# Conditioned transformer block: masked quadratic attention and routed expert feed-forward

A Trainium2 kernel in raw Bass, and a series of changes to it. Each change is traced through the code, then its result is given.

The kernel works through `UNITS` groups of four 128-token tiles: gpsimd, vector, scalar and tensor engines normalise, project, form masked squared scores and add the residual, while the sync engine stores results to `out` and to the DRAM tensor `rows`. Three modulation rows reach every partition by way of the DRAM tensor `modrow`, whose fourth row goes into `rows`. After the units, a softmax over experts and a search for one threshold per expert yield `idx`, the `CAP` token rows that each expert takes. Gpsimd gathers those rows by indirect DMA, the tensor engine runs two matmul layers per piece with a gelu between them on the scalar engine, and gpsimd scatters the results into `out` with an add. All order between engines comes from counted semaphores, and the eight banks of `ps` are reused from phase to phase.

## The inputs

The reference program's inputs, by name, type and shape:

~~~text
L0_attn_hidden_states: float32 [16, 256, 128]
L0_attn_Wq: float32 [256, 128]
L0_attn_Wk: float32 [256, 128]
L0_attn_Wv: float32 [128, 128]
L0_attn_Wo: float32 [128, 128]
L0_ffn_Ws: float32 [128, 8]
L0_ffn_bs: float32 [8]
L0_ffn_W1: float32 [8, 128, 512]
L0_ffn_b1: float32 [8, 512]
L0_ffn_W2: float32 [8, 512, 128]
L0_ffn_b2: float32 [8, 128]
L0_c: float32 [16, 128]
L0_wmod: float32 [128, 768]
~~~

## The kernel

This version passes the check below. Parts that the changes do not touch are left out, as marked.

~~~python
import concourse.bass as bass
from concourse import mybir
from contextlib import ExitStack
def adaln_block_kernel(
    nc: bass.Bass,
    x: bass.AP,
    wqk: bass.AP,
    wv: bass.AP,
    wo: bass.AP,
    ws: bass.AP,
    bs: bass.AP,
    w1: bass.AP,
    b1: bass.AP,
    w2: bass.AP,
    b2: bass.AP,
    c: bass.AP,
    wmod: bass.AP,
    out: bass.AP,
):
    fp32 = mybir.dt.float32
    bf16 = mybir.dt.bfloat16
    fp16 = mybir.dt.float16
    i32 = mybir.dt.int32
    u32 = mybir.dt.uint32
    ALU = mybir.AluOpType
    ACT = mybir.ActivationFunctionType
    AX = mybir.AxisListType
    P = 128
    NTOK, D = x.shape
    NB = c.shape[0]
    SEQ = NTOK // NB
    NT = NTOK // P
    HD = 8
    PAIRS = D // HD // 2
    FD = 16
    UT = 4
    UTOK = UT * P
    UNITS = NT // UT
    BK = 64
    NE = ws.shape[1]
    F = w1.shape[2]
    FC = F // P
    CAP = NTOK // NE
    CT = CAP // P
    EPS_LN = 1e-5
    EPS_DEN = 2e-12
    ROW = 2 * D + NE
    NC = 8
    NXG = 5
    NOB = 3
    PIECES = [(e, 0, CT) for e in range(NE - 1)] + [(NE - 1, 0, 2), (NE - 1, 2, CT)]
    LATE = NXG + 1
    NACT = 1024
    SHIFTS = [27, 24, 21, 18, 15, 12, 9, 6, 3, 0]
    COL0, COL3, COL1 = 0, 256, 320
    WH = 260
    W2 = 132
    rows = nc.dram_tensor("token_rows", (NTOK, ROW), fp32).ap()
    modrow = nc.dram_tensor("mod_rows", (4, NB * D), fp32).ap()
    ctx = ExitStack()
    with ctx:
        def sb(name, shape, dt):
            return ctx.enter_context(nc.sbuf_tensor(name, shape, dt))
        def sem(name):
            return ctx.enter_context(nc.semaphore(name))
        xall = sb("xall", [P, NT, D], fp32)
        b1_sb = sb("b1_sb", [P, NE, FC], fp32)
        b2_sb = sb("b2_sb", [P, NE, D], fp32)
        bs_sb = sb("bs_sb", [P, NE], fp32)
        ws_sb = sb("ws_sb", [P, NE], fp32)
        wqk_sb = sb("wqk_sb", [P, 4, P], fp32)
        wv_sb = sb("wv_sb", [P, 2, PAIRS * HD], fp32)
        wo_sb = sb("wo_sb", [P, D], fp32)
        ident = sb("ident", [P, P], fp32)
        ones_f = sb("ones_f", [P, P], fp32)
        mask = sb("mask", [P, 2, BK], fp32)
        half_neg = sb("half_neg", [P, UT], fp32)
        modb = sb("modb", [P, 3, NB, D], fp32)
        ga_sb, cb_sb, sb_sb = (modb[:, n, :, :] for n in range(3))
        ca_t = sb("ca_t", [P, NB], fp32)
        sa_t = sb("sa_t", [P, NB], fp32)
        c_t = sb("c_t", [P, NB], fp32)
        stats1 = sb("stats1", [P, UT, 6], fp32)
        mom1 = [sb(f"mom1_{p}", [P, UT, 2], fp32) for p in range(2)]
        vare1 = sb("vare1", [P, UT], fp32)
        rstd1 = [sb(f"rstd1_{p}", [P, UT], fp32) for p in range(2)]
# ... lines 87 to 90 left out
        HALF = 2 * 16 * UTOK // 2
# ... lines 92 to 96 left out
        def small(n):
            at = taken[0]
            taken[0] += n * D
            v = area_f[0:NB, at:at + n * D]
            return v if n == 1 else v.rearrange("b (n d) -> b n d", n=n)
        c_sb, c_exp, c_den, c_sig, c_silu = (small(1) for _ in range(5))
        mod_sb, g_sign, g_mag, modout = small(6), small(2), small(2), small(4)
        iota_i = area_f[:, taken[0]:taken[0] + CT + CAP].bitcast(i32)
        own2 = area_f[:, taken[0] + CT + CAP:taken[0] + CT + CAP + P].rearrange("p (h e c) -> p h e c", h=2, e=NE)
# ... lines 106 to 116 left out
        at += FC * CAP
        x_t = [area_f[:, at + n * CAP:at + (n + 1) * CAP] for n in range(2)]
        at += 2 * CAP
        o_b = area_f[:, at:at + CT * D].rearrange("p (j d) -> p j d", j=CT)
# ... lines 121 to 131 left out
        eps_at = sb("eps_at", [P, 2], fp32)
        y_t = [sb(f"y_t{b}", [P, SEQ // 32, 2, 32], fp32) for b in range(2)]
        y_s = sb("y_s", [P, 2 * SEQ // 32, 32], fp32)
        rec = sb("rec", [P, 2 * SEQ // 32, 2], fp32)
        y_n = sb("y_n", [P, 2 * SEQ // 32, 2, HD], fp32)
        y_d = [sb(f"y_d{b}", [P, SEQ], fp32) for b in range(2)]
        gated = sb("gated", [P, 2, D], fp32)
        x1 = [sb(f"x1_{b}", [P, 2, D], fp32) for b in range(2)]
        stats2 = sb("stats2", [P, 2, 6], fp32)
        mom2 = sb("mom2", [P, 2, 2], fp32)
        vare2 = sb("vare2", [P, 2], fp32)
        rstd2 = sb("rstd2", [P, 2], fp32)
        xn2 = sb("xn2", [P, 2, D], fp32)
        h2c = sb("h2c", [P, 2, D], fp32)
        h2 = [sb(f"h2_{b}", [P, 2, D], fp32) for b in range(2)]
        y_n2 = y_n[:, :, :, :].rearrange("p g a d -> p (g a d)").rearrange("p (t d) -> p t d", t=2)
        h2_t = sb("h2_t", [P, SEQ], fp32)
        lg = sb("lg", [P, NE, NT], fp32)
        mx = sb("mx", [P, NT], fp32)
        sh = sb("sh", [P, NE, NT], fp32)
        ex = sb("ex", [P, NE, NT], fp32)
        sm = sb("sm", [P, NT], fp32)
        rsm = sb("rsm", [P, NT], fp32)
        pr = sb("pr", [P, NE, NT], fp32)
        pr_te = sb("pr_te", [P, NT, NE], fp32)
        cnt = sb("cnt", [P, 1], fp16)
        cnt_s = sb("cnt_s", [P, 1], fp16)
# ... lines 159 to 186 left out
        ps = ctx.enter_context(nc.psum_tensor("ps", [P, 8, 512], fp32))
        B_F2, B_PV, B_FR, B_PO = 4, 5, 6, 7
        T_BANK = 0
        SLOT_BANK = [6, 0, 1, 2, 3, 7, 4, 5]
# ... lines 191 to 194 left out
        s_wf = sem("ffn_weights_loaded")
        s_c = sem("cond_loaded")
        s_k0 = sem("consts_zeroed")
        s_const = sem("consts_ready")
        s_vz = sem("v_zeroed")
        s_vinit = sem("v_ones_ready")
        s_mod = [sem(f"mod_step{n}") for n in range(13)]
        s_modst = sem("mod_rows_stored")
        s_bc = sem("mod_broadcast")
        s_gbrow = sem("gb_rows_stored")
        s_st1 = sem("ln1_stats")
        s_mo1 = sem("ln1_moments")
        s_ve1 = sem("ln1_var_eps")
        s_rs1 = sem("ln1_rstd")
        s_xn1 = sem("xn1_ready")
        s_htp = sem("h_t_psum")
        s_ht = sem("h_t_ready")
        s_qp = sem("q_psum")
        s_kp = sem("k_psum")
# ... lines 214 to 233 left out
        s_x1o = [sem(f"x1_stored{b}") for b in range(2)]
        s_st2 = sem("ln2_stats")
        s_mo2 = sem("ln2_moments")
        s_ve2 = sem("ln2_var_eps")
        s_rs2 = sem("ln2_rstd")
        s_xn2 = sem("xn2_ready")
        s_h2c = sem("h2_scaled")
        s_h2 = sem("h2_ready")
        s_x1l = sem("last_x1_ready")
        s_h2cl = sem("last_h2_scaled")
        s_h2l = sem("last_h2_ready")
        s_xc1 = sem("x_centred")
        s_h2o = [sem(f"h2_stored{b}") for b in range(2)]
        s_h2p = sem("h2_t_psum")
        s_h2t = sem("h2_t_ready")
        s_lgp = sem("logits_psum")
        s_lg = sem("logits_ready")
        s_cb = sem("routing_consts_ready")
        s_ci = sem("iota_ready")
# ... lines 253 to 257 left out
        s_pr = sem("probs_ready")
        s_pte = sem("probs_by_token")
        s_pro = sem("probs_stored")
        s_ptp = sem("probs_by_candidate_psum")
        s_rep = [sem(f"probs_repeated_{n}") for n in ("first", "second")]
# ... lines 263 to 298 left out
        NX = 3
        def wait(eng, s, v):
            if isinstance(v, int) and v <= 0:
                return
            eng.wait_ge(s, v)
        def units(eng, unit):
            unit(0, 0, True, False)
            unit(1, 1, False, False)
            with eng.Fori(0, (UNITS - 4) // 2) as it:
                for par in (0, 1):
                    unit(it * 2 + (2 + par), par, False, False)
            unit(UNITS - 2, 0, False, False)
            unit(UNITS - 1, 1, False, True)
        s_turn = sem("turn")
        def alone(eng):
            eng.sem_inc(s_turn, 1)
        block = ctx.enter_context(nc.Block(no_gpsimd_drain=True))
        @block.sync
        def _(eng):
            eng.dma_start(c_sb[:, :], c).then_inc(s_c, 16)
            for bb in range(2):
                eng.sem_inc(s_x1o[bb], 16)
                eng.sem_inc(s_h2o[bb], 16)
            xv = x.rearrange("(t p) d -> p t d", p=P)
            eng.dma_start(wmod_sb, wmod).then_inc(s_mod[10], 16)
            eng.dma_start(wqk_sb[:, :, :], wqk.rearrange("p (g m) -> p g m", g=4)).then_inc(s_wa, 16)
            eng.dma_start(wv_sb[:, :, :], wv.rearrange("p (a m) -> p a m", a=2)).then_inc(s_wa, 16)
            eng.dma_start(xall[:, UT:2 * UT, :], xv[:, UT:2 * UT, :]).then_inc(s_x1t, 16)
            eng.dma_start(wo_sb[:, :], wo).then_inc(s_wb, 16)
            eng.dma_start(ws_sb[:, :], ws).then_inc(s_wb, 16)
            eng.dma_start(bs_sb[:, :], bs.unsqueeze(0).broadcast_to([P, NE])).then_inc(s_wb, 16)
            eng.wait_ge(s_x, 16)
            for n in range(NX - 1):
                t0, t1 = (2 * UT + k * (NT - 2 * UT) // (NX - 1) for k in (n, n + 1))
                eng.dma_start(xall[:, t0:t1, :], xv[:, t0:t1, :]).then_inc(s_x, 16)
            eng.wait_ge(s_mod[9], 1)
            for n in range(4):
                eng.dma_start(modrow[n, :].rearrange("(b d) -> b d", b=NB), modout[:, n, :])\
                   .then_inc(s_modst, 16)
            eng.wait_ge(s_modst, 64)
            for n, t in enumerate((ga_sb, cb_sb, sb_sb)):
                eng.dma_start(t[:, :, :].rearrange("p b d -> p (b d)"),
                              modrow[n, :].unsqueeze(0).broadcast_to([P, NB * D])).then_inc(s_bc, 16)
            def store_x1(v, bb, last=False):
                if last:
                    eng.wait_ge(s_x1l, 1)
                else:
                    eng.wait_ge(s_x1, 2 * v + bb + 2)
                eng.dma_start(out[bass.ds((v * 2 + bb) * SEQ, SEQ), :].rearrange("(t p) d -> p t d", p=P),
                              x1[bb][:, :, :]).then_inc(s_x1o[bb], 16)
            def store_h2(v, bb, last=False):
                if last:
                    eng.wait_ge(s_h2l, 1)
                else:
                    eng.wait_ge(s_h2, 2 * v + bb + 1)
                eng.dma_start(rows[bass.ds((v * 2 + bb) * SEQ, SEQ), 0:D].rearrange("(t p) d -> p t d", p=P),
                              h2[bb][:, :, :]).then_inc(s_h2o[bb], 16)
            def store_gate(v, bb):
                b = v * 2 + bb
                eng.dma_start(rows[bass.ds(b * SEQ, SEQ), D:2 * D],
                              modrow[3, bass.ds(b * D, D)].unsqueeze(0).broadcast_to([SEQ, D])).then_inc(s_gbrow, 16)
            def unit(u, par, first, last):
                if not first:
                    for bb in range(2):
                        store_x1(u - 1, bb)
                        store_h2(u - 1, bb)
                    for bb in range(2):
                        store_gate(u - 1, bb)
            units(eng, unit)
            for bb in range(2):
                store_gate(UNITS - 1, bb)
            for bb in range(2):
                store_x1(UNITS - 1, bb, bb == 1)
                store_h2(UNITS - 1, bb, bb == 1)
            eng.dma_start(w1_sb, w1.rearrange("e p f -> p e f")).then_inc(s_wf, 16)
            for e in range(NE):
                eng.dma_start(w2_sb[:, e, :, :], w2[e, :, :].rearrange("(k p) d -> p k d", p=P)).then_inc(s_wf, 16)
        @block.gpsimd
        def _(eng):
            eng.sem_inc(s_x1, 1)
            eng.sem_inc(s_h2c, 1)
            nc.gpsimd.iota(head_i[:, :], pattern=[[0, 1]], base=0, channel_multiplier=1).then_inc(s_hi, 1)
            nc.gpsimd.memset(ident[:, :], 0.0).then_inc(s_k0, 1)
            nc.gpsimd.memset(ones_f[:, :], 1.0)
            nc.gpsimd.memset(mask[:, :, :], 1.0).then_inc(s_k0, 1)
            for p in range(2):
                nc.gpsimd.memset(wgt[p][:, :, 0, SEQ:SEQ + 3], 1.0)
                nc.gpsimd.memset(wgt[p][:, :, 1, SEQ:SEQ + 1], 0.0)
                nc.gpsimd.memset(wgt[p][:, :, 1, SEQ + 1:SEQ + 3], 1.0)
                nc.gpsimd.memset(wgt2[p][:, :, :, 2 * BK:2 * BK + 2], 0.0)
                nc.gpsimd.memset(wgt2[p][:, :, :, 2 * BK + 2:2 * BK + 3], 1.0)
# ... lines 390 to 396 left out
            eng.dma_start(b2_sb[:, :, :].rearrange("p e d -> p (e d)"),
                          b2.rearrange("e d -> (e d)").unsqueeze(0).broadcast_to([P, NE * D])).then_inc(s_bias, 16)
            def routing_constants():
                nc.gpsimd.memset(own2[:, :, :, :], 1.0)
                nc.gpsimd.memset(blk32[:, :], 1.0)
                nc.gpsimd.memset(upto[:, :], 1.0)
                nc.gpsimd.memset(after[:, :], 1.0)
                nc.gpsimd.memset(sel[:, :], 0.0)
                nc.gpsimd.memset(pick[:, :, :, 0:1], 0.0)
                nc.gpsimd.memset(pick_t[:, :, P - 1:P], 1.0).then_inc(s_cb, 1)
                eng.wait_ge(s_cb, 1)
                nc.gpsimd.affine_select(out=own2[:, :, :, :], in_=own2[:, :, :, :], compare_op=ALU.is_ge, fill=0.0,
                                        base=0, pattern=[[-NE * NC, 2], [-NC, NE], [0, NC]], channel_multiplier=1)
                nc.gpsimd.affine_select(out=blk32[:, :], in_=blk32[:, :], compare_op=ALU.is_ge, fill=0.0, base=0,
                                        pattern=[[-32, 4], [0, 32]], channel_multiplier=1)
                nc.gpsimd.affine_select(out=upto[:, :], in_=upto[:, :], compare_op=ALU.is_ge, fill=0.0, base=0,
                                        pattern=[[1, P]], channel_multiplier=-1)
                nc.gpsimd.affine_select(out=after[:, :], in_=after[:, :], compare_op=ALU.is_gt, fill=0.0, base=0,
                                        pattern=[[-1, P]], channel_multiplier=1)
                nc.gpsimd.affine_select(out=sel[:, :], in_=sel[:, :], compare_op=ALU.not_equal, fill=1.0, base=0,
                                        pattern=[[-NC, NE]], channel_multiplier=1)
                nc.gpsimd.iota(part_i[:, :], pattern=[[0, 1]], base=0, channel_multiplier=1)
                nc.gpsimd.iota(iota_i[:, 0:CT], pattern=[[P, CT]], base=0, channel_multiplier=1)
                nc.gpsimd.iota(iota_i[:, CT:CT + CAP], pattern=[[1, CAP]], base=0, channel_multiplier=0).then_inc(s_ci, 1)
                eng.wait_ge(s_ci, 1)
                nc.gpsimd.affine_select(out=own2[:, :, :, :], in_=own2[:, :, :, :], compare_op=ALU.is_ge, fill=0.0,
                                        base=NC - 1, pattern=[[NE * NC, 2], [NC, NE], [0, NC]], channel_multiplier=-1)
                nc.gpsimd.affine_select(out=blk32[:, :], in_=blk32[:, :], compare_op=ALU.is_ge, fill=0.0, base=31,
                                        pattern=[[32, 4], [0, 32]], channel_multiplier=-1)
                nc.gpsimd.tensor_copy(slot[:, :], iota_i[:, 0:CT])
                nc.gpsimd.tensor_copy(slot_i[:, :], iota_i[:, CT:CT + CAP]).then_inc(s_ci, 1)
                eng.wait_ge(s_ci, 2)
                nc.gpsimd.tensor_tensor(own[:, :].rearrange("p (e c) -> p e c", e=NE), own2[:, 0, :, :], own2[:, 1, :, :],
                                        ALU.add)
                nc.gpsimd.tensor_tensor(fold[:, :], ident[:, 0:P // 2], ident[:, P // 2:P], ALU.add).then_inc(s_ci, 1)
                eng.wait_ge(s_ci, 3)
                nc.gpsimd.tensor_scalar(fold_s[:, :], fold[:, :], -0.5, None, ALU.mult)
                nc.gpsimd.affine_select(out=before32[:, :], in_=blk32[:, :], compare_op=ALU.is_gt, fill=0.0, base=0,
                                        pattern=[[1, P]], channel_multiplier=-1).then_inc(s_cb, 1)
# ... lines 436 to 442 left out
            def rstd1_of(n, par):
                rstd(n, s_mo1, s_ve1, s_rs1, mom1[par], vare1[:, :], rstd1[par][:, :])
            def rstd2_of(v, bb):
                rstd(2 * v + bb, s_mo2, s_ve2, s_rs2, mom2, vare2[:, :], rstd2[:, :])
            def residual_add(v, bb):
                eng.wait_ge(s_x1o[bb], 16 * v + 16)
                eng.wait_ge(s_ga, 2 * v + bb + 1)
                t0 = v * UT + 2 * bb
                nc.gpsimd.tensor_tensor(x1[bb][:, :, :], gated[:, :, :], xall[:, bass.ds(t0, 2), :], ALU.add)\
                    .then_inc(s_x1, 1)
            def modulate2(v, bb):
                eng.wait_ge(s_h2o[bb], 16 * v + 16)
                n = 2 * v + bb
                eng.wait_ge(s_xn2, n + 1)
                b = v * 2 + bb
                nc.gpsimd.tensor_tensor(h2c[:, :, :], xn2[:, :, :],
                                        cb_sb[:, bass.ds(b, 1), :].broadcast_to([P, 2, D]), ALU.mult).then_inc(s_h2c, 1)
                eng.wait_ge(s_h2c, n + 2)
                nc.gpsimd.tensor_tensor(h2[bb][:, :, :], h2c[:, :, :],
                                        sb_sb[:, bass.ds(b, 1), :].broadcast_to([P, 2, D]), ALU.add).then_inc(s_h2, 1)
            def normalise1(u, par):
                eng.wait_ge(s_rs1, u + 1)
                wait(eng, s_htp, u)
                per_token = lambda t: t.unsqueeze(2).broadcast_to([P, UT, D])
                nc.gpsimd.tensor_tensor(xc1[:, :, :], xall[:, bass.ds(u * UT, UT), :], per_token(mom1[par][:, :, 0]),
                                        ALU.subtract).then_inc(s_xc1, 1)
                eng.wait_ge(s_xc1, u)
                k = nc.gpsimd.tensor_tensor(xn1[:, :, :], xc1[:, :, :], per_token(rstd1[par][:, :]), ALU.mult)
                k.then_inc(s_xn1, 1)
            rstd1_of(0, 0)
            rstd1_of(1, 1)
            def unit(u, par, first, last):
                v = u - 1
                if not last:
                    normalise1(u + 1, 1 - par)
                if first:
                    routing_constants()
                    eng.wait_ge(s_bc, 48)
                    eng.wait_ge(s_x, 16 * NX)
                if not first:
                    residual_add(v, 0)
                    rstd2_of(v, 0)
                    residual_add(v, 1)
                    modulate2(v, 0)
                    rstd2_of(v, 1)
                    modulate2(v, 1)
                if not (isinstance(u, int) and u >= UNITS - 2):
                    rstd1_of(u + 2, par)
            units(eng, unit)
            v = UNITS - 1
            residual_add(v, 0)
            rstd2_of(v, 0)
            modulate2(v, 0)
            rstd2_of(v, 1)
            def gather(e, j0=0, j1=CT):
                if j0 == 0 and e >= NXG:
                    eng.wait_ge(s_o, CT * (e - NXG + 1))
                for j in range(j0, j1):
                    if j == j0 and (e or j):
                        eng.wait_ge(s_idx, e + 1)
                    eng.indirect_dma_start(out=xg[e % NXG][:, j, :], out_offset=None, in_=rows[:, :],
                                           in_offset=bass.IndirectOffsetOnAxis(ap=idx[:, e, j:j + 1].bitcast(u32), axis=0))\
                       .then_inc(s_xh[j // 2] if e == NE - 1 else s_xg[e % NXG], 16)
            def scatter(e):
                if e:
                    eng.wait_ge(s_sc, 16 * CT * e)
                for j in range(CT):
                    eng.wait_ge(s_o, CT * e + j + 1)
                    eng.indirect_dma_start(out=out[:, :],
                                           out_offset=bass.IndirectOffsetOnAxis(ap=idx[:, e, j:j + 1].bitcast(u32), axis=0),
                                           in_=o_sb[e % NOB][:, j, :], in_offset=None, compute_op=ALU.add)\
                       .then_inc(s_sc, 16)
            eng.wait_ge(s_idx0, 1)
            for bb in range(2):
                eng.wait_ge(s_x1o[bb], 16 * UNITS + 16)
                eng.wait_ge(s_h2o[bb], 16 * UNITS + 16)
            eng.wait_ge(s_gbrow, 16 * 2 * UNITS)
            eng.wait_ge(s_pro, 16)
            gather(0, 0, 1)
            gather(0, 1, CT)
            for e in range(1, NXG):
                gather(e)
            scatter(0)
            gather(5, 0, 2)
            scatter(1)
            gather(5, 2, 4)
# ... lines 529 to 540 left out
        def _(eng):
# ... lines 542 to 545 left out
            for p in range(2):
                k = nc.scalar.activation(v_bd[p][:, :, :, :].rearrange("p j r d -> p (j r d)")
                                         .rearrange("p (a b) -> p a b", b=P),
                                         ones_f[:, :].unsqueeze(1).broadcast_to([P, 16, P]), ACT.Copy, scale=0.0)
            k.then_inc(s_vz, 1)
            def q_copy(u, g, par):
                eng.wait_ge(s_qp, 2 * u + g + 1)
                nc.scalar.activation(q_sb[par][g], ps[:, B_FR if g else B_F2, :], ACT.Copy).then_inc(s_q, 1)
# ... lines 554 to 587 left out
            def h2_copy(v, bb, bank=B_PO):
                eng.wait_ge(s_h2p, 2 * v + bb + 1)
                nc.scalar.activation(h2_t[:, :], ps[:, bank, 0:SEQ], ACT.Copy).then_inc(s_h2t, 1)
            eng.wait_ge(s_mod[11], 1)
            modulate1(0)
# ... lines 593 to 595 left out
            def unit(u, par, first, last):
                v = u - 1
                square2(u, 0)
                if not first and not (isinstance(u, int) and u == 1):
                    h2_copy(v - 1, 1)
                square(u, 0, 0, 0)
                square(u, 0, 0, 1)
                q_copy(u, 1, par)
                square(u, 0, 1, 0)
                square(u, 0, 1, 1)
                if not last:
                    modulate1(u + 1)
                square2(u, 1)
                square(u, 1, 0, 0)
                square(u, 1, 0, 1)
                if not first:
                    h2_copy(v, 0)
                if not last:
                    q_copy(u + 1, 0, 1 - par)
                    k_copy(u + 1, 1 - par)
                square(u, 1, 1, 0)
                square(u, 1, 1, 1)
                if not last:
                    v_copies(u + 1, 1 - par)
            units(eng, unit)
            h2_copy(UNITS - 2, 1)
            h2_copy(UNITS - 1, 0)
            h2_copy(UNITS - 1, 1, T_BANK)
            eng.wait_ge(s_cb, 2)
            eng.wait_ge(s_sh, 1)
            nc.scalar.activation(ex[:, :, :], sh[:, :, :], ACT.Exp).then_inc(s_ex, 1)
            eng.wait_ge(s_pr, 1)
            nc.scalar.activation(pr_rep[:, NT // 2:NT, :, :],
                                 pr[:, :, NT // 2:NT].rearrange("p e t -> p t e").unsqueeze(3)
                                 .broadcast_to([P, NT // 2, NE, NC]), ACT.Copy).then_inc(s_rep[1], 1)
            nc.scalar.activation(pr_te[:, :, :].rearrange("p t e -> p e t"), pr[:, :, :], ACT.Copy).then_inc(s_pte, 1)
            eng.wait_ge(s_pte, 1)
            with nc.allow_non_contiguous_dma(reason="eight probabilities a token"):
                eng.dma_start(rows[:, 2 * D:ROW].rearrange("(t p) e -> p t e", p=P), pr_te[:, :, :]).then_inc(s_pro, 16)
            for n in range(2, 4):
                eng.wait_ge(s_ptp, n + 1)
                nc.scalar.activation(p_all[:, 512 * n:512 * n + 512], ps[:, n, :], ACT.Copy).then_inc(s_pall, 1)
            for n in range(len(SHIFTS) - 1):
                eng.wait_ge(s_podd, 2)
                eng.wait_ge(s_bs, n + 2)
                with nc.allow_low_precision(reason="whole numbers up to 2048 are exact in float16"):
                    nc.scalar.activation(signs, p_odd, ACT.Sign, scale=-1.0, bias=base[:, 1:2].bitcast(fp32),
                                         accum_out=cnt_s[:, :]).then_inc(s_cns, 1)
# ... lines 644 to 648 left out
            eng.wait_ge(s_bias, 32)
            for n, (e, j0, j1) in enumerate(PIECES):
                for k in range(FC):
                    eng.wait_ge(s_h1, FC * n + k + 1)
                    nc.scalar.activation(g_sb[:, k, j0 * P:j1 * P], ps[:, k, j0 * P:j1 * P], ACT.Gelu_apprx_tanh,
                                         bias=b1_sb[:, e, k:k + 1]).then_inc(s_g, 1)
        @block.vector
        def _(eng):
# ... lines 657 to 692 left out
            def mask_2(u, qd):
                eng.wait_ge(s_sq, 6 * u + 3 * qd + 1)
                d = wgt2[qd][:, :, :, 0:BK].rearrange("p c b q -> p (c b) q")
                nc.vector.scalar_tensor_tensor(d, d, 1.0, mask[:, 0:1, :].broadcast_to([P, 8, BK]), ALU.add, ALU.mult)\
                    .then_inc(s_mk, 1)
            def y_out(Q, bb, qd):
                eng.wait_ge(s_pv, Q + 1)
                nc.vector.tensor_scalar(csum[:, 1:4], ps[:, B_PV, SEQ:SEQ + 3], csum[:, 0:1], None, ALU.add).then_inc(s_cs, 1)
                eng.wait_ge(s_cs, Q + 1)
                nc.vector.tensor_tensor(y_t[bb][:, :, qd, :].rearrange("p (i s) k -> p i s k", s=2),
# ... lines 703 to 748 left out
            def last_residual(v):
                eng.wait_ge(s_x1o[1], 16 * v + 16)
                eng.wait_ge(s_ga, 2 * v + 2)
                nc.vector.tensor_tensor(x1[1][:, :, :], gated[:, :, :], xall[:, v * UT + 2:v * UT + 4, :], ALU.add)\
                    .then_inc(s_x1l, 1)
# ... lines 754 to 762 left out
            def logits(v, bb, bank=B_PO):
                eng.wait_ge(s_lgp, 2 * v + bb + 1)
                nc.vector.tensor_tensor(lg[:, :, bass.ds(v * UT + 2 * bb, 2)],
                                        ps[:, bank, SEQ:SEQ + 2 * NE].rearrange("p (t e) -> p e t", t=2),
                                        bs_sb[:, :].unsqueeze(2).broadcast_to([P, NE, 2]), ALU.add).then_inc(s_lg, 1)
            eng.wait_ge(s_mod[4], 1)
            nc.vector.tensor_copy(c_t[:, :], ps[:, 0, 0:NB]).then_inc(s_mod[5], 1)
            eng.wait_ge(s_x, 16)
            moments1(0, 0)
            eng.wait_ge(s_mod[6], 1)
            nc.vector.tensor_scalar(ca_t[:, :], ps[:, 0, NB:2 * NB], 1.0, None, ALU.add)
            nc.vector.tensor_copy(sa_t[:, :], ps[:, 0, 2 * NB:3 * NB]).then_inc(s_mod[11], 1)
            eng.wait_ge(s_hi, 1)
            nc.vector.tensor_scalar(head_odd[:, :], head_i[:, :], FD, None, ALU.bitwise_and).then_inc(s_hm, 1)
# ... lines 777 to 805 left out
            k.then_inc(s_k[0], 1)
            def mod_rows():
                eng.wait_ge(s_mod[12], 1)
                nc.vector.tensor_copy(mod_sb[:, :, :].rearrange("b n d -> b (n d)")[:, 0:512], ps[0:NB, B_PO, :])
                nc.vector.tensor_copy(mod_sb[:, :, :].rearrange("b n d -> b (n d)")[:, 512:768], ps[0:NB, B_PV, 0:256])\
                    .then_inc(s_mod[7], 1)
            def gates():
# ... lines 813 to 821 left out
                nc.vector.tensor_scalar(modout[:, 1, :], mod_sb[:, 4, :], 1.0, None, ALU.add)
                nc.vector.tensor_copy(modout[:, 2, :], mod_sb[:, 3, :]).then_inc(s_mod[9], 1)
            def unit(u, par, first, last):
                v = u - 1
                if isinstance(u, int) and u == 1:
                    eng.wait_ge(s_wb, 48)
                if not first:
                    y_out(4 * v + 2, 0, 1)
                    y_norm(v, 0)
                mask_2(u, 0)
                k_copy(u, par)
                if not first and not (isinstance(u, int) and u == 1):
                    logits(v - 1, 1)
                if first:
                    mod_rows()
                mask_first(u, 0, 0)
                if first:
                    gates()
                if not first:
                    y_out(4 * v + 3, 1, 1)
                    if isinstance(u, int) and u == 1:
                        eng.wait_ge(s_bc, 48)
                    gate(v, 0)
                    y_norm(v, 1)
                    moments2(v, 0)
                mask_first(u, 0, 1)
                if not first:
                    gate(v, 1)
                    normalise2(v, 0)
                y_out(4 * u, 0, 0)
                if not first:
                    moments2(v, 1)
                mask_2(u, 1)
                mask_first(u, 1, 0)
                if not first:
                    normalise2(v, 1)
                y_out(4 * u + 1, 1, 0)
                if not first:
                    logits(v, 0)
                if not (isinstance(u, int) and u >= UNITS - 2):
                    if first:
                        eng.wait_ge(s_x, 16 * NX)
                    moments1(u + 2, par)
                mask_first(u, 1, 1)
# ... lines 866 to 888 left out
            def link(ins):
                done[0] += 1
                ins.then_inc(s_r, 1)
                eng.wait_ge(s_r, done[0])
            eng.wait_ge(s_lg, 2 * UNITS + 1)
            link(nc.vector.tensor_reduce(mx[:, :], lg[:, :, :].rearrange("p e t -> p t e"), AX.X, ALU.max))
            nc.vector.tensor_tensor(sh[:, :, :], lg[:, :, :], mx[:, :].unsqueeze(1).broadcast_to([P, NE, NT]),
# ... lines 896 to 905 left out
            nc.vector.tensor_copy(pr_rep[:, 0:NT // 2, :, :],
                                  pr[:, :, 0:NT // 2].rearrange("p e t -> p t e").unsqueeze(3)
                                  .broadcast_to([P, NT // 2, NE, NC])).then_inc(s_rep[0], 1)
            for n in range(2):
                eng.wait_ge(s_ptp, n + 1)
# ... lines 911 to 913 left out
            for n, shift in enumerate(SHIFTS):
# ... lines 915 to 944 left out
                else:
                    nc.vector.tensor_tensor(base[:, :], next_base[:, :], delta[:, :].broadcast_to([P, 2]),
                                            ALU.bitwise_or).then_inc(s_bs, 1)
            eng.wait_ge(s_bs, len(SHIFTS) + 2)
# ... lines 949 to 951 left out
            for h in range(2):
                thr_b = ps[:, 4, 64 + 4 * h:68 + 4 * h].unsqueeze(2).broadcast_to([P, 4, NT])
                nc.vector.tensor_tensor(pick[:, h, :, 1:NT + 1], pr[:, 4 * h:4 * h + 4, :], thr_b, ALU.is_gt)
                k = nc.vector.tensor_tensor(pick[:, h, :, NT + 1:2 * NT + 1], pr[:, 4 * h:4 * h + 4, :], thr_b, ALU.is_equal)
# ... lines 956 to 961 left out
            for h in range(2):
                for a in range(2):
                    g = 2 * a + h
                    k = nc.vector.tensor_scalar(begun[:, g, :], slot_i[:, :], first[:, g:g + 1], None, ALU.is_ge)
                k.then_inc(s_beg, 1)
            def count_inside(e, j0=0, j1=CT):
                eng.wait_ge(s_sl, e // 4 + 1)
                for j in range(j0, j1):
                    k = nc.vector.tensor_scalar(low[:, e % 2, j, 0:P - 1], ps[:, SLOT_BANK[e], j * P:(j + 1) * P - 1],
                                                slot[:, j:j + 1], -float(P), ALU.is_le, ALU.add,
                                                accum_out=inside[:, e, j:j + 1])
                k.then_inc(s_in0 if j1 == 1 else s_in, 1)
            def x_copy(n):
                e, j0, j1 = PIECES[n]
                eng.wait_ge(s_xtp, n + 1)
                nc.vector.tensor_copy(x_t[n % 2][:, j0 * P:j1 * P], ps[:, 6 + n % 2, j0 * P:j1 * P]).then_inc(s_xt, 1)
            count_inside(0, 0, 1)
            eng.wait_ge(s_in0, 1)
            nc.vector.scalar_tensor_tensor(tok_i[:, 0, 0:1], ps[:, SLOT_BANK[0], P - 1:P], float(P), inside[:, 0, 0:1],
                                           ALU.mult, ALU.add).then_inc(s_tok0, 1)
            count_inside(0, 1, CT)
            eng.wait_ge(s_tok0, 1)
            nc.vector.tensor_scalar(idx[:, 0, 0:1], tok_i[:, 0, 0:1], NTOK - 1, None, ALU.bitwise_and).then_inc(s_idx0, 1)
            for e in range(NE):
                eng.wait_ge(s_in, e + 1)
                j0 = 0 if e else 1
                nc.vector.scalar_tensor_tensor(tok_i[:, e, j0:], ps[:, SLOT_BANK[e], (j0 + 1) * P - 1:512:P], float(P),
                                               inside[:, e, j0:], ALU.mult, ALU.add).then_inc(s_tok, 1)
                if 0 < e < NE - 1:
                    count_inside(e + 1)
                eng.wait_ge(s_tok, e + 1)
                nc.vector.tensor_scalar(idx[:, e, j0:], tok_i[:, e, j0:], NTOK - 1, None, ALU.bitwise_and).then_inc(s_idx, 1)
                if e == 0:
                    count_inside(1)
                if e == 6:
                    x_copy(0)
            eng.wait_ge(s_bias, 32)
            for n, (e, j0, j1) in enumerate(PIECES):
                if n + 1 < LATE:
                    x_copy(n + 1)
                if e >= NOB:
                    eng.wait_ge(s_sc, 16 * CT * (e - NOB + 1))
                g = xg[e % NXG]
                for j in range(j0, j1):
                    c = CT * e + j
                    eng.wait_ge(s_op, c + 1)
                    if e:
# ... lines 1009 to 1012 left out
                    nc.vector.scalar_tensor_tensor(o_sb[e % NOB][:, j, :], o_b[:, j, :],
                                                   g[:, j, 2 * D + e:2 * D + e + 1], g[:, j, D:2 * D],
                                                   ALU.mult, ALU.mult).then_inc(s_o, 1)
                if LATE <= n + 1 < len(PIECES):
                    x_copy(n + 1)
        @block.tensor
        def _(eng):
# ... lines 1020 to 1090 left out
            def to_h2_t(v, bb, last=False):
                if last and bb:
                    eng.wait_ge(s_h2l, 1)
                else:
                    eng.wait_ge(s_h2, 2 * v + bb + 1)
                eng.wait_ge(s_ga, 2 * v + (1 if last and bb == 0 else 2))
                if bb and not last:
                    eng.wait_ge(s_lg, 2 * v + 2)
# ... lines 1099 to 1108 left out
            def keep_busy(n):
                for i in range(n):
                    mm(ps[:, B_PV, :], begun[:, 0, 0:P], begun[:, 0, :], start=True, stop=True)
# ... lines 1112 to 1114 left out
            eng.wait_ge(s_mod[3], 1)
            tr(ps[:, 0, 0:NB], c_silu[:, :], ident[0:NB, 0:NB]).then_inc(s_mod[4], 1)
            eng.wait_ge(s_mod[5], 1)
            eng.wait_ge(s_mod[10], 16)
            mm(ps[:, 0, NB:2 * NB], wmod_sb[:, D:2 * D], c_t[:, :], start=True, stop=True)
            mm(ps[:, 0, 2 * NB:3 * NB], wmod_sb[:, 0:D], c_t[:, :], start=True, stop=True).then_inc(s_mod[6], 1)
            keep_busy(11)
            eng.wait_ge(s_wa, 32)
# ... lines 1123 to 1128 left out
            def unit(u, par, first, last):
                v = u - 1
                later = not first and not (isinstance(u, int) and u == 1)
                if isinstance(u, int) and u == 1:
                    eng.wait_ge(s_wb, 48)
                scores_2(u, par, 0)
                if first:
                    mm(ps[0:NB, B_PO, :], c_t[:, :], wmod_sb[:, 0:512], start=True, stop=True)
                    mm(ps[0:NB, B_PV, 0:256], c_t[:, :], wmod_sb[:, 512:768], start=True, stop=True).then_inc(s_mod[12], 1)
                if later:
                    to_h2_t(v - 1, 1)
                project_k(u, 1)
                scores(u, par, 0, 0)
                project_q(u, 1)
                if later:
                    route(v - 1, 1)
                if not first:
                    weighted(v, 1 - par, 1, 1)
                    project_out(v, 0)
                scores(u, par, 0, 1)
                if first:
                    eng.wait_ge(s_mod[7], 1)
                weighted(u, par, 0, 0)
                if not last:
                    to_h_t(u + 1)
                if not first:
                    project_out(v, 1)
                scores_2(u, par, 1)
                if not last:
                    project_q(u + 1, 0)
                scores(u, par, 1, 0)
                weighted(u, par, 0, 1)
                if not first:
                    to_h2_t(v, 0)
                if not last:
                    project_k(u + 1, 0)
                scores(u, par, 1, 1)
                if not first:
                    route(v, 0)
                if not last:
                    project_v(u + 1)
                weighted(u, par, 1, 0)
# ... lines 1171 to 1175 left out
            project_out(v, 0)
            eng.wait_ge(s_sq, 6 * UNITS)
            project_out(v, 1, T_BANK)
            to_h2_t(v, 0, True)
# ... lines 1180 to 1191 left out
            for n in range(len(SHIFTS)):
# ... lines 1193 to 1196 left out
                eng.wait_ge(s_cnt, n + 1)
                mm(ps[:, 4, 0:NE * NC], cnt[:, 0:1].broadcast_to([P, P]), fold[:, :], start=last, stop=True)                    .then_inc(s_tot, 1)
            eng.wait_ge(s_ts, 1)
            mm(ps[:, 4, 64:64 + NE], ones_f[:, :], thr_sel[:, :], start=True, stop=True).then_inc(s_thp, 1)
# ... lines 1201 to 1223 left out
            def to_x_t(n):
                e, j0, j1 = PIECES[n]
                if e == NE - 1:
                    eng.wait_ge(s_xh[j0 // 2], 32)
                else:
                    eng.wait_ge(s_xg[e % NXG], 16 * CT * (e // NXG + 1))
                if n == 1:
                    eng.wait_ge(s_idx, 6)
                if n >= 2:
                    eng.wait_ge(s_xt, n - 1)
                for j in range(j0, j1):
                    k = tr(ps[:, 6 + n % 2, j * P:(j + 1) * P], xg[e % NXG][:, j, 0:D], ident[:, :])
                k.then_inc(s_xtp, 1)
            to_x_t(0)
            for n, (e, j0, j1) in enumerate(PIECES):
                eng.wait_ge(s_xt, n + 1)
                for k in range(FC):
                    if n:
                        eng.wait_ge(s_g, FC * (n - 1) + k + 1)
                    else:
                        eng.wait_ge(s_idx, k + 2)
                    mm(ps[:, k, j0 * P:j1 * P], w1_sb[:, e, k * P:(k + 1) * P], x_t[n % 2][:, j0 * P:j1 * P],
                       start=True, stop=True).then_inc(s_h1, 1)
                if n + 1 < LATE:
                    to_x_t(n + 1)
                eng.wait_ge(s_g, FC * n + FC)
                if n == 0:
                    eng.wait_ge(s_idx, NE)
                for j in range(j0, j1):
                    if CT * e + j >= 2:
                        eng.wait_ge(s_ob, CT * e + j - 1)
                    for k in range(FC):
                        last = mm(ps[:, 4 + j % 2, j * P:(j + 1) * P], g_sb[:, k, j * P:(j + 1) * P], w2_sb[:, e, k, :],
                                  start=(k == 0), stop=(k == FC - 1))
                    last.then_inc(s_op, 1)
                if LATE <= n + 1 < len(PIECES):
                    to_x_t(n + 1)
def kernel(L0_attn_hidden_states, L0_attn_Wq, L0_attn_Wk, L0_attn_Wv, L0_attn_Wo, L0_ffn_Ws, L0_ffn_bs, L0_ffn_W1,
# ... lines 1262 to 1282 left out
    for name, v in ins.items():
        v = np.ascontiguousarray(v)
        arrays[f"in_{name}"] = v
        args.append(nc.dram_tensor(f"in_{name}", v.shape, _mybir.dt.from_np(v.dtype), kind="ExternalInput").ap())
    args.append(nc.dram_tensor("out_y", (nb * seq, d), _mybir.dt.float32, kind="ExternalOutput").ap())
# ... lines 1288 to 1291 left out
~~~

## The check

Each version is built for the chip and then run in the instruction-level simulator with its race detector on. The run must end, and the outputs must be finite and agree with the reference within bounds. A version can fail by a data race (a PSUM bank conflict among them), a semaphore race, a deadlock, NaN or inf, wrong values, a read of memory that it has not written, or a refusal by the build. The simulator fills memory that was never written with NaN and refuses most reads of bytes that still belong to an earlier tile.

## Change 1, to the kernel above

~~~diff
--- before.py
+++ after.py
@@ -498,7 +498,9 @@
                 if j0 == 0 and e >= NXG:
                     eng.wait_ge(s_o, CT * (e - NXG + 1))
                 for j in range(j0, j1):
-                    if j == j0 and (e or j):
+                    if e == 0 and j == 0:
+                        eng.wait_ge(s_idx0, 1)
+                    elif j == j0:
                         eng.wait_ge(s_idx, e + 1)
                     eng.indirect_dma_start(out=xg[e % NXG][:, j, :], out_offset=None, in_=rows[:, :],
                                            in_offset=bass.IndirectOffsetOnAxis(ap=idx[:, e, j:j + 1].bitcast(u32), axis=0))\
@@ -512,7 +514,6 @@
                                            out_offset=bass.IndirectOffsetOnAxis(ap=idx[:, e, j:j + 1].bitcast(u32), axis=0),
                                            in_=o_sb[e % NOB][:, j, :], in_offset=None, compute_op=ALU.add)\
                        .then_inc(s_sc, 16)
-            eng.wait_ge(s_idx0, 1)
             for bb in range(2):
                 eng.wait_ge(s_x1o[bb], 16 * UNITS + 16)
                 eng.wait_ge(s_h2o[bb], 16 * UNITS + 16)
~~~

The change moves the wait on `s_idx0` from ahead of the store waits into `gather`, directly before the first indirect DMA, and rewrites the condition for the `s_idx` waits. Two things are to be checked: whether every gather of `idx[:, e, j:j + 1]` follows a wait covering that column, and whether the waits on `s_x1o`, `s_h2o`, `s_gbrow` and `s_pro` still precede every read of `rows`.

The vector engine writes `idx[:, 0, 0:1]` in the instruction that increments `s_idx0`. Because of `j0 = 0 if e else 1`, the one that takes `s_idx` to 1 writes columns 1 onward of expert 0, and for each later expert e the one that takes it to e + 1 writes all columns of that expert. `gather(0, 0, 1)` runs only j = 0 and waits for `s_idx0` at 1. `gather(0, 1, CT)` meets `elif j == j0:` at j = 1 and waits for `s_idx` at 1. `gather(e)` waits for e + 1 on its first column, and both calls for expert 5 wait for 6. Each column read lies behind its writer.

`s_x1o[bb]` and `s_h2o[bb]` start at 16 and gain 16 from each of `UNITS` stores, which is `16 * UNITS + 16`. `store_gate` runs twice per unit, which is `16 * 2 * UNITS`, and one DMA brings `s_pro` to 16. These six waits still stand before `gather(0, 0, 1)`, the first read of `rows`. Only they lie between the old and the new place of the `s_idx0` wait, so no access lost its cover.

Verdict: it passes the check.

Result: the version passed the check.

## Change 2, to the kernel above

~~~diff
--- before.py
+++ after.py
@@ -1247,8 +1247,8 @@
                 if n + 1 < LATE:
                     to_x_t(n + 1)
                 eng.wait_ge(s_g, FC * n + FC)
-                if n == 0:
-                    eng.wait_ge(s_idx, NE)
+                if n < 2:
+                    eng.wait_ge(s_idx, 7 + n)
                 for j in range(j0, j1):
                     if CT * e + j >= 2:
                         eng.wait_ge(s_ob, CT * e + j - 1)
~~~

The change replaces the tensor engine's single wait for `s_idx` at `NE`, before the first piece's second matmuls, with waits for 7 and 8 before the first two pieces'. Two things are to be checked: whether the first piece's write to `ps` bank 4 follows the vector engine's last slot read there, and whether its write to bank 5 follows the last slot read there.

`SLOT_BANK = [6, 0, 1, 2, 3, 7, 4, 5]` puts expert 6's slots in bank 4 and expert 7's in bank 5. For each e the vector engine reads the bank into `tok_i`, waits for `s_tok` at e + 1, writes `idx` and brings `s_idx` to e + 1. The first piece's j = 0 matmul writes bank 4 behind `s_idx` at 7, so expert 6's read has finished. Bank 4 is ordered.

The j = 1 matmul of the same piece writes `ps[:, 4 + j % 2, ...]`, bank 5, also behind only 7. At 7 the vector engine has still to run `x_copy(0)` and then expert 7's `tok_i` read of bank 5; `s_idx` reaches 8 after that read. The tensor engine's `s_xt` wait is met by `x_copy(0)`, which precedes the read. `to_x_t(1)` asks for `s_idx` at 6, the `s_g` waits concern the scalar engine, and `s_ob` is awaited only from j = 2. The wait for 8 belongs to the second piece.

Nothing keeps the matmul off bank 5 during the read, a pairing that the Trainium skill's "PSUM — Partial Sum Buffer" page calls a collision even on disjoint columns.

Verdict: it fails with a data race.

Result: the version failed with a data race.

~~~text
PsumBankConflict: PSUM bank conflict (core 0): PE WRITE(ps) and the earlier DVE READ(ps) both use PSUM bank 5, partitions 0-31, and nothing orders them: the earlier instruction is DVE instruction #584 and engine PE is only synchronized with DVE instructions through #583. Two engines may not access one 2048-byte PSUM bank within the same 32-partition quadrant at the same time, reads included and whether or not their bytes overlap (here partitions 0-127 on DVE and 0-127 on PE): the bank is one single-ported RAM per partition and the hardware does not arbitrate. On trn2 the NEFF runs to completion and NRT reports TRAINIUM_NC_ERROR_TYPE_PSUM_COLLISION (NRT_EXEC_COMPLETED_WITH_ERR, code 1004), a colliding read can return corrupted data and a colliding Activation or DVE write is mostly dropped; measured for every pairing of a PE write, an Activation read or write and a DVE read or write in one block, clean across quadrants and across banks. Order the two with a semaphore wait, or put them on different banks. (neuron-cc's scheduler fences such pairs, in a pass concourse does not run; Tile serializes the accesses to each PSUM bank.)
[cut]
~~~

## Change 3, on top of change 1

~~~diff
--- before.py
+++ after.py
@@ -74,6 +74,7 @@
         ident = sb("ident", [P, P], fp32)
         ones_f = sb("ones_f", [P, P], fp32)
         mask = sb("mask", [P, 2, BK], fp32)
+        gb_mod = sb("gb_mod", [NB, D], fp32)
         half_neg = sb("half_neg", [P, UT], fp32)
         modb = sb("modb", [P, 3, NB, D], fp32)
         ga_sb, cb_sb, sb_sb = (modb[:, n, :, :] for n in range(3))
@@ -201,6 +202,7 @@
         s_mod = [sem(f"mod_step{n}") for n in range(13)]
         s_modst = sem("mod_rows_stored")
         s_bc = sem("mod_broadcast")
+        s_gbk = sem("gb_kept")
         s_gbrow = sem("gb_rows_stored")
         s_st1 = sem("ln1_stats")
         s_mo1 = sem("ln1_moments")
@@ -332,10 +334,10 @@
                 t0, t1 = (2 * UT + k * (NT - 2 * UT) // (NX - 1) for k in (n, n + 1))
                 eng.dma_start(xall[:, t0:t1, :], xv[:, t0:t1, :]).then_inc(s_x, 16)
             eng.wait_ge(s_mod[9], 1)
-            for n in range(4):
+            for n in range(3):
                 eng.dma_start(modrow[n, :].rearrange("(b d) -> b d", b=NB), modout[:, n, :])\
                    .then_inc(s_modst, 16)
-            eng.wait_ge(s_modst, 64)
+            eng.wait_ge(s_modst, 48)
             for n, t in enumerate((ga_sb, cb_sb, sb_sb)):
                 eng.dma_start(t[:, :, :].rearrange("p b d -> p (b d)"),
                               modrow[n, :].unsqueeze(0).broadcast_to([P, NB * D])).then_inc(s_bc, 16)
@@ -353,26 +355,21 @@
                     eng.wait_ge(s_h2, 2 * v + bb + 1)
                 eng.dma_start(rows[bass.ds((v * 2 + bb) * SEQ, SEQ), 0:D].rearrange("(t p) d -> p t d", p=P),
                               h2[bb][:, :, :]).then_inc(s_h2o[bb], 16)
-            def store_gate(v, bb):
-                b = v * 2 + bb
-                eng.dma_start(rows[bass.ds(b * SEQ, SEQ), D:2 * D],
-                              modrow[3, bass.ds(b * D, D)].unsqueeze(0).broadcast_to([SEQ, D])).then_inc(s_gbrow, 16)
             def unit(u, par, first, last):
                 if not first:
                     for bb in range(2):
                         store_x1(u - 1, bb)
                         store_h2(u - 1, bb)
-                    for bb in range(2):
-                        store_gate(u - 1, bb)
             units(eng, unit)
-            for bb in range(2):
-                store_gate(UNITS - 1, bb)
             for bb in range(2):
                 store_x1(UNITS - 1, bb, bb == 1)
                 store_h2(UNITS - 1, bb, bb == 1)
             eng.dma_start(w1_sb, w1.rearrange("e p f -> p e f")).then_inc(s_wf, 16)
             for e in range(NE):
                 eng.dma_start(w2_sb[:, e, :, :], w2[e, :, :].rearrange("(k p) d -> p k d", p=P)).then_inc(s_wf, 16)
+            eng.wait_ge(s_pte, 1)
+            with nc.allow_non_contiguous_dma(reason="eight probabilities a token"):
+                eng.dma_start(rows[:, 2 * D:ROW].rearrange("(t p) e -> p t e", p=P), pr_te[:, :, :]).then_inc(s_pro, 16)
         @block.gpsimd
         def _(eng):
             eng.sem_inc(s_x1, 1)
@@ -476,6 +473,8 @@
                 if not last:
                     normalise1(u + 1, 1 - par)
                 if first:
+                    eng.wait_ge(s_mod[9], 1)
+                    nc.gpsimd.tensor_copy(gb_mod[:, :], modout[:, 3, :]).then_inc(s_gbk, 1)
                     routing_constants()
                     eng.wait_ge(s_bc, 48)
                     eng.wait_ge(s_x, 16 * NX)
@@ -494,6 +493,9 @@
             rstd2_of(v, 0)
             modulate2(v, 0)
             rstd2_of(v, 1)
+            eng.wait_ge(s_gbk, 1)
+            eng.dma_start(rows[:, D:2 * D].rearrange("(b n) d -> b n d", b=NB),
+                          gb_mod[:, :].unsqueeze(1).broadcast_to([NB, SEQ, D])).then_inc(s_gbrow, 16)
             def gather(e, j0=0, j1=CT):
                 if j0 == 0 and e >= NXG:
                     eng.wait_ge(s_o, CT * (e - NXG + 1))
@@ -517,7 +519,7 @@
             for bb in range(2):
                 eng.wait_ge(s_x1o[bb], 16 * UNITS + 16)
                 eng.wait_ge(s_h2o[bb], 16 * UNITS + 16)
-            eng.wait_ge(s_gbrow, 16 * 2 * UNITS)
+            eng.wait_ge(s_gbrow, 16)
             eng.wait_ge(s_pro, 16)
             gather(0, 0, 1)
             gather(0, 1, CT)
@@ -630,9 +632,6 @@
                                  pr[:, :, NT // 2:NT].rearrange("p e t -> p t e").unsqueeze(3)
                                  .broadcast_to([P, NT // 2, NE, NC]), ACT.Copy).then_inc(s_rep[1], 1)
             nc.scalar.activation(pr_te[:, :, :].rearrange("p t e -> p e t"), pr[:, :, :], ACT.Copy).then_inc(s_pte, 1)
-            eng.wait_ge(s_pte, 1)
-            with nc.allow_non_contiguous_dma(reason="eight probabilities a token"):
-                eng.dma_start(rows[:, 2 * D:ROW].rearrange("(t p) e -> p t e", p=P), pr_te[:, :, :]).then_inc(s_pro, 16)
             for n in range(2, 4):
                 eng.wait_ge(s_ptp, n + 1)
                 nc.scalar.activation(p_all[:, 512 * n:512 * n + 512], ps[:, n, :], ACT.Copy).then_inc(s_pall, 1)
@@ -972,10 +971,6 @@
                                                 slot[:, j:j + 1], -float(P), ALU.is_le, ALU.add,
                                                 accum_out=inside[:, e, j:j + 1])
                 k.then_inc(s_in0 if j1 == 1 else s_in, 1)
-            def x_copy(n):
-                e, j0, j1 = PIECES[n]
-                eng.wait_ge(s_xtp, n + 1)
-                nc.vector.tensor_copy(x_t[n % 2][:, j0 * P:j1 * P], ps[:, 6 + n % 2, j0 * P:j1 * P]).then_inc(s_xt, 1)
             count_inside(0, 0, 1)
             eng.wait_ge(s_in0, 1)
             nc.vector.scalar_tensor_tensor(tok_i[:, 0, 0:1], ps[:, SLOT_BANK[0], P - 1:P], float(P), inside[:, 0, 0:1],
@@ -994,9 +989,12 @@
                 nc.vector.tensor_scalar(idx[:, e, j0:], tok_i[:, e, j0:], NTOK - 1, None, ALU.bitwise_and).then_inc(s_idx, 1)
                 if e == 0:
                     count_inside(1)
-                if e == 6:
-                    x_copy(0)
+            def x_copy(n):
+                e, j0, j1 = PIECES[n]
+                eng.wait_ge(s_xtp, n + 1)
+                nc.vector.tensor_copy(x_t[n % 2][:, j0 * P:j1 * P], ps[:, 6 + n % 2, j0 * P:j1 * P]).then_inc(s_xt, 1)
             eng.wait_ge(s_bias, 32)
+            x_copy(0)
             for n, (e, j0, j1) in enumerate(PIECES):
                 if n + 1 < LATE:
                     x_copy(n + 1)
@@ -1248,8 +1246,8 @@
                 if n + 1 < LATE:
                     to_x_t(n + 1)
                 eng.wait_ge(s_g, FC * n + FC)
-                if n == 0:
-                    eng.wait_ge(s_idx, NE)
+                if n < 2:
+                    eng.wait_ge(s_idx, 7 + n)
                 for j in range(j0, j1):
                     if CT * e + j >= 2:
                         eng.wait_ge(s_ob, CT * e + j - 1)
~~~

The change writes the gate columns with one DMA from `gb_mod`, moves the probability store to the sync queue, moves `x_copy(0)` after the index loop, and splits the `s_idx` wait. Two things are to be checked: whether the first matmuls into `ps` banks 4 and 5 follow the slot reads there, and whether `s_gbrow` at 16 means `rows[:, D:2 * D]` is completely written.

`SLOT_BANK` gives expert 6 bank 4 and expert 7 bank 5. `x_copy(0)` now stands after the index loop, whose last pass waits for `s_tok` at 8, the increment of the `tok_i` read of bank 5. Expert 6's read was awaited one pass earlier, at 7. The first piece's matmuls begin with `eng.wait_ge(s_xt, n + 1)`, and `x_copy(0)` makes that first increment. Both reads are therefore complete before banks 4 and 5 are written, and `s_idx` at 7 or 8 adds nothing needed. Pass 7 awaits only the vector engine's own `s_in` and `s_tok`, and the `s_bias` wait now ahead of `x_copy(0)` needs only the two bias DMAs that gpsimd issues before its units, so the move blocks nothing.

One DMA writes `rows[:, D:2 * D]` as NB blocks of SEQ rows. Since `SEQ = NTOK // NB`, that is every token. Its source `gb_mod` is copied behind `s_mod[9]`, and `eng.wait_ge(s_gbk, 1)` holds the DMA until the copy is done. It alone adds 16 to `s_gbrow`, and the Trainium skill's "DMA: Bandwidth & Descriptors" page states that the full 16 means all data landed. `s_pro` likewise gets 16 from one store, now on the sync queue.

Verdict: it passes the check.

Result: the version passed the check.

## Change 4, on top of change 3

~~~diff
--- before.py
+++ after.py
@@ -56,7 +56,7 @@
     WH = 260
     W2 = 132
     rows = nc.dram_tensor("token_rows", (NTOK, ROW), fp32).ap()
-    modrow = nc.dram_tensor("mod_rows", (4, NB * D), fp32).ap()
+    modrow = nc.dram_tensor("mod_rows", (3, NB * D), fp32).ap()
     ctx = ExitStack()
     with ctx:
         def sb(name, shape, dt):
@@ -516,10 +516,11 @@
                                            out_offset=bass.IndirectOffsetOnAxis(ap=idx[:, e, j:j + 1].bitcast(u32), axis=0),
                                            in_=o_sb[e % NOB][:, j, :], in_offset=None, compute_op=ALU.add)\
                        .then_inc(s_sc, 16)
+            eng.wait_ge(s_idx0, 1)
             for bb in range(2):
                 eng.wait_ge(s_x1o[bb], 16 * UNITS + 16)
                 eng.wait_ge(s_h2o[bb], 16 * UNITS + 16)
-            eng.wait_ge(s_gbrow, 16)
+            eng.wait_ge(s_gbrow, 16 * 2 * UNITS)
             eng.wait_ge(s_pro, 16)
             gather(0, 0, 1)
             gather(0, 1, CT)
~~~

The change shrinks `modrow` to three rows, adds a wait on `s_idx0` before the store waits, and sets the gather's `s_gbrow` wait to `16 * 2 * UNITS`. Two things are to be checked: whether every access to `modrow` stays within three rows, and whether the increments of `s_gbrow` in this version add up to the value waited for.

The sync engine stores `modrow[n, :]` under `for n in range(3):` and broadcasts `modrow[n, :]` for the three tensors `ga_sb`, `cb_sb`, `sb_sb`. Both loops use rows 0 to 2, and the gate columns come from `gb_mod`. Three rows suffice. The added wait for `s_idx0` at 1 is met as well: the vector engine makes that increment before its index loop, with no gathered row needed.

`s_gbrow` is incremented by gpsimd's single DMA from `gb_mod`, by 16. `store_gate`, with two increments per unit, is absent from the version it starts from. Gpsimd now awaits `16 * 2 * UNITS`; `units` peels four units, so `UNITS` is no less than 4 and the value no less than 128. The count stays at 16.

Gpsimd stops before `gather(0, 0, 1)`, so `s_xg[0]` never reaches `16 * CT`. The tensor engine stops in `to_x_t(0)`, and `s_xtp` stays 0. The vector engine then stops in `x_copy(0)`, leaving `s_xt` at 0. No first-layer matmul raises `s_h1`, and the scalar engine stops before its first gelu. No engine can release gpsimd.

Verdict: it deadlocks.

Result: the version deadlocked.

~~~text
DeadlockException: Deadlock detected!
simulate(): machine quiescent with 36 timeline(s) still parked — deadlock:
  core 0 I-1318: parked on SemWait { wait: SyncWait { sync_type: semaphore, id: 224, ant_name: Some("hidden_psum"), wait_mode: sem_ge_imm, wait_value: Some(1), wait_reg: None }, receive_overhead_ns: 8 }
  core 0 I-1320: parked on DeviceAcquire { device: Engine { engine: Activation, component: WAIT_STAGE }, role: OTHER, parts: DeviceParts { mask: 65535, mode: 0 } }
  core 0 I-1322: parked on DeviceAcquire { device: Engine { engine: Activation, component: WAIT_STAGE }, role: OTHER, parts: DeviceParts { mask: 65535, mode: 0 } }
  core 0 I-1324: parked on DeviceAcquire { device: Engine { engine: Activation, component: WAIT_STAGE }, role: OTHER, parts: DeviceParts { mask: 65535, mode: 0 } }
[cut]
~~~
